# A change to a kernel

A Trainium2 kernel in raw Bass. Each change is traced through the code before it is run; then its result is given, and at the end why.

## The inputs

From the reference program:

~~~python
kernel_name = 'mk_conv_preact_d2_conv_nchw256_r4_45886f'
~~~

The reference program's inputs, by name, type and shape:

~~~text
x: float32 [8, 64, 16, 16]
L0_conv_W_qkv: float32 [256, 64]
L0_conv_b_qkv: float32 [256]
L0_conv_W1: float32 [32, 64]
L0_conv_b1: float32 [32]
L0_conv_W2: float32 [64, 32]
L0_conv_b2: float32 [64]
L0_conv_Wp: float32 [64, 64]
L0_conv_bp: float32 [64]
L1_conv_w_om: float32 [108, 64, 3, 3]
L1_conv_b_om: float32 [108]
L1_conv_w_dcn: float32 [64, 64, 3, 3]
~~~

## The kernel

This version passes the check below. Parts that the changes do not touch are left out, as marked.

~~~python
import concourse.bass as bass
from concourse import mybir
from contextlib import ExitStack
B, C, H, W = 8, 64, 16, 16
HW = H * W
HALVES = 2
J = B // HALVES
P = HALVES * C
N = J * HW
ALL = B * HW
TAPS = 9
PH, PW = H + 2, W + 2
HEADS, HD = 8, 8
SCALE = float(HD) ** -0.5
EPS = 1e-5
GC = 2
DG = 4
CG = C // DG
PAIRS = (TAPS + 1) // 2
OM = 3 * DG * TAPS
ND = DG * TAPS
STACK = 3 * ND
STRIP = 2
# ... lines 24 to 26 left out
ROWS = STRIP + 2 * REACH
QUARTERS = ROWS // 2
SHIFTS = 7
CENTER = SHIFTS // 2
FIRST_ROW = -(1 + REACH) - ROWS * CENTER
SROWS = H + 2 * (1 + REACH)
TROWS = ROWS * (SHIFTS - 1) + SROWS
BANK = 512
HF = HW // 2
CHUNKS = 3
TC = TAPS // CHUNKS
CONV = [0, 1, 2, 3]
TAPSTEPS = 6
POOL_TAPS = 3
STEPS = TAPS
T = B * STEPS
WIDE = QUARTERS * HW
RING = 12
UNITS = T // 2
HX = 6
LEAD = 3
SIDE = STRIPS // 2
SP = STRIP * W
DX = DG * W
# ... lines 51 to 56 left out
MSLOT = 3 * BANK + 3 * HW
# ... lines 58 to 61 left out
PAIRS_AT = {(0, 1): (5, 4), (0, 2): (6, 4), (0, 3): (7, 4), (0, 4): (8, 4),
# ... lines 63 to 73 left out
def seventh(i, m):
    at = i * STEPS + m - 1
# ... lines 76 to 84 left out
def bass_local_attention_then_deformable_conv(nc, x, cf, wom, sel16, rows16, out):
    fp32, bf16, fp16 = mybir.dt.float32, mybir.dt.bfloat16, mybir.dt.float16
# ... lines 87 to 89 left out
    AX = mybir.AxisListType
    KEPT = [("gnp", P), ("gnd", P), ("ident", P), ("wfin", PAIRS * C), ("fold", C), ("bias", 8), ("table", 5)]
    ATTENTION = [("wqkv", 4 * P), ("w1", P), ("w2", P), ("wp", P), ("headsum", 2 * 32)]
    with ExitStack() as ctx:
        def sb(name, shape, dt=fp32):
            return ctx.enter_context(nc.sbuf_tensor(name, shape, dt))
        def sem(name):
            return ctx.enter_context(nc.semaphore(name))
        def views(words, *names):
            out_, at = {}, 0
# ... lines 100 to 104 left out
        kept = sb("kept", [P, sum(n for _, n in KEPT)])
        cst = views(kept, *KEPT)
        gnp, gnd, ident, bias = (cst[k] for k in ("gnp", "gnd", "ident", "bias"))
        bcast = sb("bcast", [P, (2 * DG + 2 * J) * P], fp16)
        by_rows = sb("by_rows", [P, 2 * QUARTERS * P], fp16)
        selx = sb("selx", [STACK + 2, TAPS * P], bf16)
        own = sb("own_group", [P, DG])
        shiftbias = sb("shiftbias", [P, SHIFTS])
        sely = sb("s_sely", [STACK + 2, PAIRS * P], bf16)
        selm = sb("s_selm", [STACK + 2, 3 * P + 3 * C], bf16)
        wa = sb("wa", [P, 3 * C])
# ... lines 116 to 121 stand in the diff
        pair = sb("pair", [P, 4 * J])
        gap2 = sb("gap2", [P, J])
        vareps = sb("vareps", [P, J])
        rstd = sb("rstd", [P, J])
        PAD = J * PH * PW
        vals = sb("vals_attw", [P, 3 * 6 * C])
        cst.update(views(vals, *ATTENTION))
        attw = vals[:, 0:sum(n for _, n in ATTENTION)]
        conv_words = sb("conv_staged", [P, TAPSTEPS * OM + 2 * PAD])
        v = views(conv_words, ("womt", TAPSTEPS * OM), ("dup0", PAD), ("dup1", PAD))
        womt, dup = v["womt"], [v["dup0"], v["dup1"]]
        x_words = sb("x_parts", [P, 2 * N + P + 3 * BANK + BANK])
# ... lines 134 to 140 left out
        prod = smp[:, 0:TAPS * N]
        ATT = [("pooled", N), ("q", N), ("chans", N), ("hidden", N), ("img", PAD), ("kpad", PAD), ("hsum", J * PH * W),
               ("gate", N), ("att", N), ("vpad", PAD), ("dlog", TAPS * HF), ("lmax", HF), ("den", HF)]
        window_words = sb("windows_attention", [P, max(len(PAIRROWS) * P + 2 * MSLOT, sum(n for _, n in ATT))])
        v = views(window_words, *ATT)
        pooled, q, chans, hidden, img, kpad, hsum, gate, att, vpad, dlog, lmax, den = (v[k] for k, _ in ATT)
        v = views(window_words, ("xs", len(PAIRROWS) * P), ("masks", 2 * MSLOT))
        xs, masks = v["xs"], v["masks"]
        INSIDE = (SROWS - 2 * STRIP) * DX
        homes = [smp[:, 0:INSIDE], smp[:, STEPS * WIDE - WIDE:][:, 0:INSIDE], xs[:, len(INNER) * P:][:, 0:INSIDE],
                 x_words[:, N:N + INSIDE]]
# ... lines 152 to 158 stand in the diff
        amax = sb("amax", [OM, len(CONV) + 1])
        far = sb("far", [1, 2])
        choice = sb("choice", [1, 1], i32)
        ybias = sb("ybias", [P, 1])
        x2seq = sb("x2seq", [C, ALL])
        ps = ctx.enter_context(nc.psum_tensor("ps", [P, 8 * BANK], fp32))
        def bank(i, n=1):
            return ps[:, i * BANK:(i + n) * BANK]
        def images(t, w=HW):
            return t[:, :].rearrange("p (j n) -> p j n", j=J)
        def padded(t):
            return t[:, :].rearrange("p (j r c) -> p j r c", j=J, r=PH)
        def shifted(t, tap):
            return padded(t)[:, :, tap // 3:tap // 3 + H, tap % 3:tap % 3 + W]
        def halfimages(ap, c):
            return grid(ap)[:, 2 * c:2 * c + 2]
        def grid(ap):
            return ap.rearrange("p (j r c) -> p j r c", j=J, r=H)
        def group_mask(rows):
            return own[:, :].unsqueeze(1).unsqueeze(3).to_broadcast([P, rows, DG, W])
        def staged_image(j):
            return staged[:, j * SROWS * DX:(j + 1) * SROWS * DX].rearrange("p (r d x) -> p r d x", r=SROWS, d=DG)
        def by_matrix(a, quarter):
            at = a * QUARTERS + quarter
            return by_rows[:, at * P:(at + 1) * P]
# ... lines 184 to 189 stand in the diff
            at = c % 2 * MSLOT
            if k < 3:
                return masks[:, at + k * BANK:at + (k + 1) * BANK]
            return masks[:, at + 3 * BANK + (k - 3) * HW:at + 3 * BANK + (k - 2) * HW]
        def mask_of(i, part):
            c, side_ = divmod(i, 2)
            at = c % 2 * MSLOT
            if part < 2:
                m = masks[:, at:at + 3 * BANK].rearrange("p (k i n) -> p k i n", k=3, i=2)[:, :, side_, part * HF:(part + 1) * HF]
            else:
                m = masks[:, at + 3 * BANK:at + MSLOT].rearrange("p (k i n) -> p k i n", k=3, i=2)[:, :, side_]
            return m.rearrange("p k (s n) -> p s k n", n=SP)
        s_x = [sem("s_x0"), sem("s_x1")]
        s_cst, s_wom, s_sel, s_rows = sem("s_cst"), sem("s_wom"), sem("s_sel"), sem("s_rows")
        s_zero = sem("s_zero")
        s_bn = sem("s_bn")
# ... lines 206 to 215 stand in the diff
        s_x2, s_x2seq = sem("s_x2"), sem("s_x2seq")
        s_tall, s_dup0, s_dup1 = sem("s_tall"), sem("s_dup0"), sem("s_dup1")
        s_conv, s_omraw, s_om, s_parts = (sem(n) for n in ("s_conv", "s_omraw", "s_om", "s_parts"))
        s_stack = {k: [sem(f"s_{k}stack{n}") for n in range(len(CONV))] for k in "xym"}
        s_amaxed = sem("s_amaxed")
        s_amax, s_amaxT, s_choice = sem("s_amax"), sem("s_amaxT"), sem("s_choice")
        s_byrows = sem("s_byrows")
        s_staged, s_ybias, s_shiftbias = sem("s_staged"), sem("s_ybias"), sem("s_shiftbias")
        s_tr, s_xsa, s_xsd = sem("s_tr"), sem("s_xsa"), sem("s_xsd")
        s_mb, s_mask = sem("s_mb"), sem("s_mask")
        s_sely, s_absy, s_hiy, s_uy, s_loy = (sem(n) for n in ("s_sely", "s_absy", "s_hiy", "s_uy", "s_loy"))
        s_selx, s_absx, s_hatx = (sem(n) for n in ("s_selx", "s_absx", "s_hatx"))
        s_by, s_mult, s_chunk, s_vals, s_fin, s_acc = (sem(n) for n in (
            "s_by", "s_mult", "s_chunk", "s_vals", "s_fin", "s_acc"))
        s_settled = sem("s_settled")
        s_half, s_y, s_out = sem("s_half"), sem("s_y"), sem("s_out")
        PER = {s_selx: UNITS, s_absx: UNITS, s_hatx: UNITS, s_by: T, s_mult: T, s_chunk: CHUNK * B, s_vals: VALS * B, s_fin: B,
               s_acc: B, s_half: B, s_sely: 3 * B, s_absy: 3 * B, s_hiy: 3 * B, s_uy: 2 * 3 * B, s_loy: 3 * B,
               s_mb: SLICES * len(CONV), s_mask: SLICES * len(CONV), s_tr: groups(None), s_xsa: (groups(None) + 1) // 2,
               s_xsd: groups(None) // 2}
        FEWER = {s_tr: 4, s_xsa: 2, s_xsd: 2}
        def reach(eng, signal, n, it):
            if not isinstance(it, int):
                eng.wait_ge(signal, it * PER[signal] - FEWER.get(signal, 0) + n)
            elif n > 0:
                eng.wait_ge(signal, n)
# ... lines 242 to 251 stand in the diff
            for c in range(2):
                sp.dma_start(xin[:, c * BANK:(c + 1) * BANK], x[:, c * BANK:(c + 1) * BANK]).then_inc(s_x[c], 16)
            sp.dma_start(bcast[:, 2 * DG * P:], sel16["bcast"][:, 3 * DG * P:]).then_inc(s_bcast, 16)
            sp.dma_start(womt[:, :], wom).then_inc(s_wom, 16)
            sp.dma_start(selx[:, :].bitcast(u16), sel16["selx"]).then_inc(s_selxd, 16)
            sp.dma_start(bcast[:, 0:2 * DG * P], sel16["bcast"][:, DG * P:3 * DG * P]).then_inc(s_byd, 16)
            sp.dma_start(sely[:, :].bitcast(u16), sel16["sely"]).then_inc(s_sel, 16)
            for k in range(3):
                for a in range(2):
                    sp.dma_start(selm[:, k * P + a * C:k * P + (a + 1) * C].bitcast(u16).rearrange("p (d c) -> p d c", d=DG),
                                 mask_columns(sel16["selm"], 3 * a + k)).then_inc(s_sel, 16)
                sp.dma_start(selm[:, 3 * P + k * C:3 * P + (k + 1) * C].bitcast(u16).rearrange("p (d c) -> p d c", d=DG),
# ... lines 264 to 277 left out
            for i in range(B):
                sp.wait_ge(s_y, i + 1)
                sp.dma_start(in_order(out, i), result[:, i * HW:(i + 1) * HW]).then_inc(s_out, 16)
# ... lines 281 to 283 left out
            with sp.If(passes > 1):
                for i in range(B):
                    sp.wait_ge(s_y, B + i + 1)
                    sp.dma_start(in_order(out, i), result[:, i * HW:(i + 1) * HW]).then_inc(s_out, 16)
                sp.wait_ge(s_out, 2 * 16 * B)
        @block.gpsimd
        def _(pool):
            nc.gpsimd.memset(img[:, :], 0.0).then_inc(s_zero, 1)
            nc.gpsimd.memset(hsum[:, :], 0.0).then_inc(s_zero, 1)
            nc.gpsimd.memset(minushalf[:, :], -0.5).then_inc(s_zero, 1)
            nc.gpsimd.memset(kpad[:, :], 0.0).then_inc(s_zero, 1)
            nc.gpsimd.memset(vpad[:, :], 0.0).then_inc(s_zero, 1)
            nc.gpsimd.memset(wb[:, :], 0.0).then_inc(s_wzero, 1)
            nc.gpsimd.memset(dup[0], 0.0).then_inc(s_zero, 1)
            nc.gpsimd.memset(dup[1], 0.0).then_inc(s_zero, 1)
# ... lines 299 to 311 stand in the diff
                dst = by_rows[:, a * QUARTERS * P:(a + 1) * QUARTERS * P].rearrange("p (r d x) -> p r d x", r=ROWS, d=DG)
                nc.gpsimd.tensor_copy(dst, src).then_inc(s_byrows, 1)
            pool.wait_ge(s_ev, 8)
            for t in range(2):
                pool.wait_ge(s_pbcopy, t + 1)
                nc.gpsimd.tensor_tensor(grid(prod[:, t * N:(t + 1) * N]), grid(prod[:, t * N:(t + 1) * N]),
# ... lines 318 to 324 stand in the diff
            nc.gpsimd.tensor_tensor(rstd[:, :], vareps[:, :], minushalf[:, :], ALU.pow).then_inc(s_rstd, 1)
            def stage(j, shift):
                rows = images(tall)[:, j, bass.ds(shift * (ROWS * W), SROWS * W)].rearrange("p (r x) -> p r x", r=SROWS)
                nc.gpsimd.tensor_tensor(staged_image(j), rows.unsqueeze(2).to_broadcast([P, SROWS, DG, W]), group_mask(SROWS),
                                        ALU.mult).then_inc(s_staged, 1)
            def low_y(i, e, it):
                k, w = 3 * i + e, YW[e]
                d = disty[C:P, k % 2 * BANK:k % 2 * BANK + w]
                hi = haty[i % 2][C:P, e * BANK:e * BANK + w]
# ... lines 334 to 338 left out
                nc.gpsimd.tensor_scalar(d, d, -1.0, 1.0, ALU.add, ALU.mult).then_inc(s_uy, 1)
                reach(pool, s_uy, 2 * k + 2, it)
                nc.gpsimd.tensor_tensor(hi, d, hi, ALU.add).then_inc(s_loy, 1)
# ... lines 342 to 357 left out
                    sampling(it)
        @block.scalar
        def _(act):
            act.dma_start(kept[:, :], cf[:, 0:kept.shape[1]]).then_inc(s_kept, 16)
            act.dma_start(attw, cf[:, kept.shape[1]:]).then_inc(s_cst, 16)
            act.wait_ge(s_kept, 16)
            act.wait_ge(s_zero, 5)
            nc.scalar.copy(by_tap[:, :].rearrange("p (a d c) -> p a d c", a=2, d=DG),
                           ident.rearrange("p (d a c) -> p a d c", a=2, d=DG)).then_inc(s_perm, 1)
# ... lines 367 to 374 stand in the diff
            nc.scalar.copy(wa3[lower, 1], swapped[lower, 0]).then_inc(s_wfin, 1)
            nc.scalar.copy(wa3[upper, 0:3:2], straight[upper, 1:3]).then_inc(s_wfin, 1)
            nc.scalar.copy(wa3[upper, 1], swapped[upper, 2]).then_inc(s_wfin, 1)
            nc.scalar.copy(wb3[lower, 0:3:2, 0], straight[lower, 3:5]).then_inc(s_wfin, 1)
# ... lines 379 to 416 stand in the diff
            nc.scalar.copy(shifted(dup[1], 4)[0:C], source).then_inc(s_dup1, 1)
            nc.scalar.copy(shifted(dup[1], 3)[C:P], source).then_inc(s_dup1, 1)
            def offsets(n):
                act.wait_ge(s_conv, n + 1)
                if n >= 2:
                    act.wait_ge(s_amaxed, n - 1)
                o = om[:, n % 2 * BANK:(n % 2 + 1) * BANK]
                nc.scalar.activation(o, bank(4 + n % 2 * 2)[0:OM], ACT.Identity, bias=bias[0:OM, 7:8]).then_inc(s_omraw, 1)
                act.wait_ge(s_omraw, n + 1)
                nc.scalar.activation(o[0:ND], o[0:ND], ACT.Tanh, scale=0.5).then_inc(s_om, 1)
            def window_out(g, it, src):
                reach(act, s_tr, g + 1, it)
                nc.scalar.copy(xs[:, g * BANK:(g + 1) * BANK], bank(src)).then_inc(s_xsa, 1)
            def mask_out(c, k, it):
# ... lines 431 to 433 left out
                nc.scalar.copy(mask_slice(c, k), bank(7)[:, 0:BANK if k < 3 else HW]).then_inc(s_mask, 1)
            def distance_y(i, e, it):
# ... lines 436 to 439 left out
                if isinstance(it, int):
                    nc.scalar.activation(d, bank(7)[:, 0:w], ACT.Abs).then_inc(s_absy, 1)
                else:
                    nc.scalar.activation(d, bank(7)[:, 0:w], ACT.Abs, bias=ybias[:, :]).then_inc(s_absy, 1)
                reach(act, s_absy, k + 1, it)
                reach(act, s_by, STEPS * (i - 1), it)
                nc.scalar.activation(haty[i % 2][:, e * BANK:e * BANK + w], d, ACT.Relu, bias=1.0,
                                     scale=-1.0).then_inc(s_hiy, 1)
            def hat_x(v, it):
# ... lines 449 to 451 left out
                nc.scalar.activation(h, bank(5), ACT.Abs).then_inc(s_absx, 1)
                reach(act, s_absx, v + 1, it)
                nc.scalar.activation(h, h, ACT.Relu, bias=1.0, scale=-1.0).then_inc(s_hatx, 1)
# ... lines 455 to 472 left out
            for i in range(3):
                act.dma_start(stack["x"][i * ND:(i + 1) * ND, 0:BANK], parts[2 * ND:3 * ND, 0, i]).then_inc(s_stack["x"][0], 16)
# ... lines 475 to 496 left out
        def _(dve):
            chain = [0]
            def link(ins):
                chain[0] += 1
                ins.then_inc(s_dve, 1)
                dve.wait_ge(s_dve, chain[0])
            def norm_stats(src, j):
                for i in (j, j + 1):
                    nc.vector.bn_stats(halfstat[:, 6 * i:6 * i + 6], src[:, i * HW:(i + 1) * HW]).then_inc(s_bn, 1)
# ... lines 506 to 509 left out
            def norm(src, n):
# ... lines 511 to 515 left out
                nc.vector.scalar_tensor_tensor(vareps[:, :], gap2[:, :], EPS, var, ALU.add, ALU.add).then_inc(s_eps, 1)
# ... lines 517 to 524 left out
            dve.wait_ge(s_zero, 2)
            norm(xin, 1)
            for j in range(J):
                ins = normalise(shifted(img, 4)[:, j], xin, j)
            link(ins)
            for c in range(2):
                im = padded(img)[:, 2 * c:2 * c + 2]
                hs = hsum[:, :].rearrange("p (j r c) -> p j r c", j=J, r=PH)[:, 2 * c:2 * c + 2]
                mid = hs[:, :, 1:H + 1, :]
                po = halfimages(pooled[:, :], c)
                link(nc.vector.tensor_tensor(mid, im[:, :, 1:H + 1, 0:W], im[:, :, 1:H + 1, 1:W + 1], ALU.add))
                link(nc.vector.tensor_tensor(mid, mid, im[:, :, 1:H + 1, 2:W + 2], ALU.add))
                link(nc.vector.tensor_tensor(po, hs[:, :, 0:H, :], hs[:, :, 1:H + 1, :], ALU.add))
                nc.vector.tensor_tensor(po, po, hs[:, :, 2:H + 2, :], ALU.add).then_inc(s_pool, 1)
            dve.wait_ge(s_kept, 16)
            nc.vector.tensor_reduce(own[:, :], ident.rearrange("p (h d c) -> p d h c", h=HALVES, d=DG), AX.XY,
                                    ALU.add).then_inc(s_own, 1)
# ... lines 542 to 552 stand in the diff
            d3 = dlog[:, :].rearrange("p (t n) -> p t n", t=TAPS)
            link(nc.vector.tensor_reduce(lmax[:, :], logits.rearrange("p t n -> p n t"), AX.X, ALU.max))
            for k in range(CHUNKS):
# ... lines 556 to 587 stand in the diff
                nc.vector.tensor_tensor(att[:, cols], bank(2 + c), gate[:, cols], ALU.mult).then_inc(s_attn, 1)
            for c in range(2):
                cols = slice(c * BANK, (c + 1) * BANK)
                dve.wait_ge(s_proj, c + 1)
                nc.vector.scalar_tensor_tensor(x2[:, cols], bank(c), bias[:, 6:7], xin[:, cols], ALU.add,
                                               ALU.add).then_inc(s_x2, 1)
            for c in range(2):
# ... lines 595 to 607 stand in the diff
            def stage(j):
                dve.wait_ge(s_tall, j + 1)
                rows = images(tall)[:, j, (ROWS * CENTER + STRIP) * W:(ROWS * CENTER + SROWS - STRIP) * W]
                rows = rows.rearrange("p (r x) -> p r x", x=W).unsqueeze(2).to_broadcast([P, SROWS - 2 * STRIP, DG, W])
                nc.vector.tensor_tensor(homes[j].rearrange("p (r d x) -> p r d x", d=DG, x=W), rows,
                                        group_mask(SROWS - 2 * STRIP), ALU.mult).then_inc(s_staged, 1)
            dve.wait_ge(s_own, 1)
            for j in range(2):
                stage(j)
            dve.wait_ge(s_x2seq, 16 * HALVES)
            dve.wait_ge(s_dup0, 2)
            def offset_part(n, step):
# ... lines 620 to 631 left out
                elif step == 3:
                    nc.vector.tensor_tensor(part[2], rest, part[1], ALU.subtract).then_inc(s_parts, 1)
# ... lines 634 to 636 left out
            def window_out(g, it, src):
                reach(dve, s_tr, g + 1, it)
                nc.vector.tensor_copy(xs[:, g * BANK:(g + 1) * BANK], bank(src)).then_inc(s_xsd, 1)
            def multiply(t, it):
# ... lines 641 to 649 left out
                rows = bank(t % 2 * 2, 2)[:, 0:WIDE].rearrange("p (q n) -> p q n", n=HW)
                cols = hx[:, t // 2 % HX * BANK + t % 2 * HW:][:, 0:HW]
                nc.vector.tensor_tensor(pairs, rows, cols.unsqueeze(1).to_broadcast([P, QUARTERS, HW]),
                                        ALU.mult).then_inc(s_mult, 1)
            def values(i, part, it):
# ... lines 655 to 661 left out
                sums = bank(6 if part == 1 else 4)[:, 0:w].rearrange("p (s k n) -> p s k n", k=3, n=SP)
                dst = vals[:, part * w:(part + 1) * w].rearrange("p (s k n) -> p s k n", k=3, n=SP)
                nc.vector.tensor_tensor(dst, sums, mask_of(i, part), ALU.mult).then_inc(s_vals, 1)
            def accumulate(i, it):
# ... lines 666 to 671 left out
                else:
                    nc.vector.tensor_tensor(a, lower, a, ALU.add).then_inc(s_half, 1)
                    reach(dve, s_half, i + 1, it)
                nc.vector.tensor_tensor(a, upper, a, ALU.add).then_inc(s_acc, 1)
            def finish(i, n):
                if n == 1:
                    dve.wait_ge(s_acc, i + 1)
                nc.vector.scalar_tensor_tensor(result[:, i * HW:(i + 1) * HW], acc[:, i * HW:(i + 1) * HW], 0.0,
                                               in_order(x2seq, i), ALU.max, ALU.add).then_inc(s_y, 1)
            def farthest():
# ... lines 682 to 685 left out
                nc.vector.tensor_scalar(choice[0:1, 0:1], far[0:1, 1:2], 1.0, None, ALU.add).then_inc(s_choice, 1)
# ... lines 687 to 743 left out
        def _(pe):
            def pair_stats(n):
                pe.wait_ge(s_stats, n * J)
                nc.tensor.matmul(bank(7)[:, 0:2 * J], gnp, meanvar[:, :], start=True, stop=True)
                nc.tensor.matmul(bank(7)[:, 2 * J:4 * J], gnd, meanvar[:, :], start=True, stop=True).then_inc(s_pair, 1)
            def dense(dst, w, src, c, signal):
                nc.tensor.matmul(bank(dst + c), w, src[:, c * BANK:(c + 1) * BANK], start=True, stop=True).then_inc(signal, 1)
            def keep_warm(products):
                for _ in range(products):
                    nc.tensor.matmul(bank(3), ident, kept[:, 0:BANK], start=True, stop=True)
# ... lines 754 to 770 stand in the diff
                else:
                    pe.wait_ge(s_prodpool, n)
                for part in range(2):
                    for j in (2 * c, 2 * c + 1):
                        ins = nc.tensor.matmul(ps[32 * j:32 * j + 32, t * HF:(t + 1) * HF],
                                               cst["headsum"][:, 32 * part:32 * part + 32],
                                               prod[:, t * N + j * HW + part * HF:][:, 0:HF], start=(part == 0),
                                               stop=(part == 1), skip_group_check=True)
                ins.then_inc(s_log, 1)
            mine = TAPS - POOL_TAPS
            for c in range(2):
                for k in range(POOL_TAPS):
# ... lines 783 to 800 stand in the diff
                    ins = nc.tensor.matmul(bank(2 + c), ident, prod[:, t * N + c * BANK:][:, 0:BANK],
# ... lines 802 to 824 stand in the diff
                dense(0, cst["wp"], att, c, s_proj)
            keep_warm(2)
            pair_stats(2)
            keep_warm(4)
            def convolve(n, k):
                h, j = n // 2, n % 2 * 2
                ky, single = divmod(k, 2)
                if k == 0:
                    if h == 0:
                        pe.wait_ge(s_dup0, n + 1)
# ... lines 835 to 838 left out
                ins = nc.tensor.matmul(bank(4 + n % 2 * 2)[0:OM], womt[:, k * OM:(k + 1) * OM],
                                       shifted(dup[h], 3 * ky + 2 * single)[:, j:j + 2], start=(k == 0),
                                       stop=(k == TAPSTEPS - 1))
                if k == TAPSTEPS - 1:
                    ins.then_inc(s_conv, 1)
            def windows(g, it, dst):
                settled(pe, it)
                for k in range(4):
                    j, odd, m = PAIRROWS[4 * g + k]
                    if isinstance(it, int):
                        at = (STRIP * (m - 1) + odd) * DX
                        rows = homes[j][:, at:at + STRIP * DX]
                    else:
                        at = (j * SROWS + STRIP * m + odd) * DX
                        rows = staged[:, at:at + STRIP * DX]
                    ins = nc.tensor.transpose(bank(dst)[:, k * P:(k + 1) * P], rows, ident)
                ins.then_inc(s_tr, 1)
# ... lines 856 to 860 left out
            def spread_mask(c, k, it):
# ... lines 862 to 864 left out
                if k < 3:
                    nc.tensor.matmul(bank(7), selm[:, k * P:(k + 1) * P], src, start=True, stop=True).then_inc(s_mb, 1)
                    return
                w = selm[:, 3 * P + (k - 3) * C:3 * P + (k - 2) * C]
                for half in range(2):
                    ins = nc.tensor.matmul(bank(7)[half * C:(half + 1) * C, 0:HW], w,
                                           src.rearrange("p (i h n) -> p h i n", i=2, h=2)[:, half], start=True, stop=True)
                ins.then_inc(s_mb, 1)
            def select_y(i, e, it):
                if isinstance(it, int) and e == 0 and i % 2 == 0:
                    pe.wait_ge(s_stack["y"][i // 2], 16 * 3)
                for k in range(YW[e] // HW):
                    p = 2 * e + k
                    ins = nc.tensor.matmul(bank(7)[:, k * HW:(k + 1) * HW], sely[:, p * P:(p + 1) * P],
                                           stack["y"][:, i * HW:(i + 1) * HW], start=True, stop=True)
                ins.then_inc(s_sely, 1)
            def select_x(v, it):
# ... lines 882 to 884 left out
                for k in range(2):
                    i, tap = divmod(2 * v + k, STEPS)
                    ins = nc.tensor.matmul(bank(5)[:, k * HW:(k + 1) * HW], selx[:, tap * P:(tap + 1) * P],
                                           stack["x"][:, i * HW:(i + 1) * HW], start=True, stop=True)
                ins.then_inc(s_selx, 1)
            def spread_y(t, it):
# ... lines 891 to 895 left out
                for k in range(QUARTERS):
                    at = t % 2 * 2 * BANK + k * HW
                    ins = nc.tensor.matmul(ps[:, at:at + HW], by_matrix(a, QUARTERS - 1 - k),
                                           haty[i % 2][:, p * HW:(p + 1) * HW], start=True, stop=True)
                ins.then_inc(s_by, 1)
# ... lines 901 to 910 left out
            def product(i, ki, m, side, dst, start, stop):
                first, strips = strips_with(m, side)
                rows, inner = pair_of_rows(i, ki, m)
                at = (first - side * SIDE) * 3 * SP
# ... lines 915 to 919 left out
            def products(i, tiles, dst, part, it):
                lists = [needed(i, ki, side, it) for ki, side in tiles]
                for m in range(part * 3, part * 3 + 3):
                    for n, (ki, side) in enumerate(tiles):
                        at = side * SIDE + m
                        if at in lists[n]:
                            ins = product(i, ki, at, side, dst[n * C:(n + 1) * C], at == lists[n][0], at == lists[n][-1])
                if part:
                    ins.then_inc(s_chunk, 1)
# ... lines 929 to 940 left out
            def final(i, it):
# ... lines 942 to 948 left out
                def below(h, kj, top, stop=False):
                    at = (2 * kj + top) * C
# ... lines 951 to 964 left out
            def sampling(it):
                for t in range(T):
# ... lines 967 to 992 left out
                    if (i, m) in PAIRS_AT and isinstance(it, int):
                        g, dst = PAIRS_AT[i, m]
# ... lines 995 to 1040 left out
            pe.wait_ge(s_wfin, 8)
# ... lines 1042 to 1061 left out
def _layout(a):
# ... lines 1063 to 1068 left out
    def rows(v):
# ... lines 1070 to 1075 left out
    spread = np.zeros((J, 2, HALVES * HEADS, J, 2, P))
# ... lines 1077 to 1082 left out
    wfin = np.zeros((DG, 2, CG, PAIRS, C), np.float32)
# ... lines 1084 to 1091 left out
    bias = np.stack([rows(bq[:, t]) for t in range(4)] + [
# ... lines 1093 to 1153 left out
~~~

## The check

Each version is built for the chip and then run in the instruction-level simulator with its race detector on. The run must end, and the outputs must be finite and agree with the reference within bounds. A version can fail by a data race, a semaphore race, a deadlock, NaN or inf, wrong values, a read of memory that it has not written, or a refusal by the build. The simulator fills memory that was never written with NaN and refuses most reads of bytes that still belong to an earlier tile.

## Change 1, to the kernel above

~~~diff
--- before.py
+++ after.py
@@ -116,6 +116,8 @@
         wb = sb("wb", [P, 6 * C])
         by_tap = sb("by_tap", [P, P])
         b2half = sb("b2half", [P, 1])
+        threehalf = sb("threehalf", [P, 1])
+        cross = sb("cross", [P, C], fp16)
         minushalf = sb("minushalf", [P, J])
         halfstat = sb("halfstat", [P, 6 * J])
         meanvar = sb("meanvar", [P, 2 * J])
@@ -152,7 +154,7 @@
         hx = sb("hx_selx", [P, HX * BANK])
         haty2 = sb("haty", [P, 2 * PAIRS * HW], fp16)
         haty = [haty2[:, k * PAIRS * HW:(k + 1) * PAIRS * HW] for k in range(2)]
-        phi, plo = haty2[:, 0:TAPS * HF], haty2[:, TAPS * HF:2 * TAPS * HF]
+        halves = [haty2[:, k * PAIRS * HW:(k + 1) * PAIRS * HW] for k in range(2)]
         disty = sb("disty", [P, 2 * BANK])
         tall = sb("tall", [P, J * TROWS * W])
         stack = {k: sb(f"stack_{k}", [STACK + 2, ALL], bf16) for k in "xym"}
@@ -184,6 +186,8 @@
         def in_order(t, i):
             h, j = divmod(i, J)
             return t[:, (j * HALVES + h) * HW:(j * HALVES + h + 1) * HW]
+        def parts_at(c):
+            return [slice(0, C), slice(C, P)][::1 - 2 * c]
         def mask_columns(t, tap):
             return t[:, tap // 2 * P:(tap // 2 + 1) * P].rearrange("p (d e c) -> p e d c", d=DG, e=2)[:, tap % 2]
         def mask_slice(c, k):
@@ -206,10 +210,11 @@
         s_kept, s_bcast, s_byd, s_selxd, s_own = sem("s_kept"), sem("s_bcast"), sem("s_byd"), sem("s_selxd"), sem("s_own")
         s_perm, s_wtap, s_wzero, s_wfin = sem("s_perm"), sem("s_wtap"), sem("s_wzero"), sem("s_wfin")
         s_stats, s_pair, s_eps, s_rstd = sem("s_stats"), sem("s_pair"), sem("s_eps"), sem("s_rstd")
-        s_pool, s_qkv, s_ev, s_chans = sem("s_pool"), sem("s_qkv"), sem("s_ev"), sem("s_chans")
-        s_up, s_hid, s_down, s_gate = sem("s_up"), sem("s_hid"), sem("s_down"), sem("s_gate")
-        s_prod, s_prodpool, s_log, s_dlog, s_exp, s_prob, s_hi, s_lo = (sem(n) for n in (
-            "s_prod", "s_prodpool", "s_log", "s_dlog", "s_exp", "s_prob", "s_hi", "s_lo"))
+        s_pool, s_qkv, s_qps, s_ev, s_chans = (sem(n) for n in ("s_pool", "s_qkv", "s_qps", "s_ev", "s_chans"))
+        s_up, s_hid, s_down, s_tanh, s_gate = (sem(n) for n in ("s_up", "s_hid", "s_down", "s_tanh", "s_gate"))
+        s_prod, s_prodpool, s_log, s_dlog, s_exp, s_hi, s_lo = (sem(n) for n in (
+            "s_prod", "s_prodpool", "s_log", "s_dlog", "s_exp", "s_hi", "s_lo"))
+        s_stacked, s_den, s_recip, s_rhi, s_rlo = (sem(n) for n in ("s_stacked", "s_den", "s_recip", "s_rhi", "s_rlo"))
         s_pb, s_pv, s_pbcopy, s_pvpool, s_pvsum, s_att, s_attn, s_proj = (sem(n) for n in (
             "s_pb", "s_pv", "s_pbcopy", "s_pvpool", "s_pvsum", "s_att", "s_attn", "s_proj"))
         s_dve = sem("s_dve")
@@ -242,10 +247,13 @@
         def settled(eng, it):
             if not isinstance(it, int):
                 eng.sem_inc(s_settled, 1)
-        QKV = [(0, 0), (1, 0), (0, 1), (1, 1), (3, 0), (3, 1), (2, 0), (2, 1)]
-        QK = 4
-        BORDER = [2, 0, 3, 1] + list(range(4, TAPS))
-        PB = [4, 6, 0]
+        QKV = [(0, 0), (1, 0), (3, 0), (0, 1), (1, 1), (2, 0), (3, 1), (2, 1)]
+        QKV_BANK = [6, 4, 3, 7, 5, 4, 6, 5]
+        K_OUT, Q_OUT, CHANS_OUT, V_OUT = [1, 3], [2, 4], [5, 7], [6, 8]
+        RECIP = TAPS
+        BORDER = [2, 0, 3, 1, 4, 5, 6, 7, RECIP, 8]
+        PB = [4, 0, 6]
+        PV = {t: n + 1 for n, t in enumerate(t for t in BORDER if t > 1)}
         block = ctx.enter_context(nc.Block())
         @block.sync
         def _(sp):
@@ -299,13 +307,17 @@
             pool.wait_ge(s_zero, 7)
             pool.wait_ge(s_eps, 1)
             nc.gpsimd.tensor_tensor(rstd[:, :], vareps[:, :], minushalf[:, :], ALU.pow).then_inc(s_rstd, 1)
-            pool.wait_ge(s_pool, 2)
-            nc.gpsimd.memset(tall[:, :], 0.0).then_inc(s_zero, 1)
-            for c in range(2):
-                pool.wait_ge(s_ev, 2 + 2 * c)
+            pool.wait_ge(s_kept, 16)
+            nc.gpsimd.tensor_tensor(cross[:, :], ident[:, 0:C], ident[:, C:P], ALU.add).then_inc(s_stacked, 1)
+            pool.wait_ge(s_bcast, 16)
+            nc.gpsimd.tensor_tensor(bcast[:, 2 * DG * P:(2 * DG + J) * P], bcast[:, 2 * DG * P:(2 * DG + J) * P],
+                                    bcast[:, (2 * DG + J) * P:], ALU.add).then_inc(s_stacked, 1)
+            for c in range(2):
+                pool.wait_ge(s_ev, Q_OUT[c])
                 for t in range(TAPS - POOL_TAPS, TAPS):
                     nc.gpsimd.tensor_tensor(halfimages(prod[:, t * N:(t + 1) * N], c), halfimages(q[:, :], c),
                                             shifted(kpad, t)[:, 2 * c:2 * c + 2], ALU.mult).then_inc(s_prodpool, 1)
+            nc.gpsimd.memset(tall[:, :], 0.0).then_inc(s_zero, 1)
             pool.wait_ge(s_byd, 16)
             for a in range(2):
                 src = bcast[:, 0:2 * DG * P].rearrange("p (d a r x) -> p a r d x", d=DG, a=2, r=WROWS)[:, a, 0:ROWS]
@@ -318,7 +330,7 @@
                                         shifted(vpad, t), ALU.mult).then_inc(s_pvpool, 1)
             pool.wait_ge(s_pvpool, 2)
             nc.gpsimd.tensor_tensor(prod[:, 0:N], prod[:, 0:N], prod[:, N:2 * N], ALU.add).then_inc(s_pvpool, 1)
-            pool.wait_ge(s_pv, 6)
+            pool.wait_ge(s_pv, PV[7])
             nc.gpsimd.tensor_tensor(prod[:, 6 * N:7 * N], prod[:, 6 * N:7 * N], prod[:, 7 * N:8 * N],
                                     ALU.add).then_inc(s_pvpool, 1)
             pool.wait_ge(s_eps, 2)
@@ -367,8 +379,8 @@
             act.wait_ge(s_wtap, 1)
             act.wait_ge(s_wzero, 1)
             lower, upper = slice(0, C), slice(C, P)
-            straight = bank(5)[:, 0:PAIRS * C].rearrange("p (k o) -> p k o", o=C)
-            swapped = bank(6)[:, 0:PAIRS * C].rearrange("p (k o) -> p k o", o=C)
+            straight = bank(1)[:, 0:PAIRS * C].rearrange("p (k o) -> p k o", o=C)
+            swapped = bank(2)[:, 0:PAIRS * C].rearrange("p (k o) -> p k o", o=C)
             wa3 = wa[:, :].rearrange("p (k o) -> p k o", o=C)
             wb3 = wb[:, :].rearrange("p (k h o) -> p k h o", k=3, h=2)
             nc.scalar.copy(wa3[lower, 0:3:2], straight[lower, 0:2]).then_inc(s_wfin, 1)
@@ -379,38 +391,57 @@
             nc.scalar.copy(wb3[lower, 1, 0], swapped[lower, 3]).then_inc(s_wfin, 1)
             nc.scalar.copy(wb3[upper, 0:3:2, 1], swapped[upper, 3:5]).then_inc(s_wfin, 1)
             nc.scalar.copy(wb3[upper, 1, 1], straight[upper, 3]).then_inc(s_wfin, 1)
+            def out_of_q(c):
+                act.wait_ge(s_qkv, 3 * c + 1)
+                nc.scalar.activation(bank(6 + c), bank(6 + c), ACT.Identity, bias=bias[:, 0:1],
+                                     scale=1.0 / TAPS).then_inc(s_qps, 1)
+                out_of_qkv(3 * c + 1)
+                act.wait_ge(s_qps, c + 1)
+                nc.scalar.copy(q[:, c * BANK:(c + 1) * BANK], bank(6 + c)).then_inc(s_ev, 1)
             def out_of_qkv(n):
                 t, c = QKV[n]
-                dst = {0: halfimages(q[:, :], c), 1: shifted(kpad, 4)[:, 2 * c:2 * c + 2],
-                       2: shifted(vpad, 4)[:, 2 * c:2 * c + 2], 3: halfimages(chans[:, :], c)}[t]
+                dst = {1: shifted(kpad, 4)[:, 2 * c:2 * c + 2], 2: shifted(vpad, 4)[:, 2 * c:2 * c + 2],
+                       3: halfimages(chans[:, :], c)}[t]
                 act.wait_ge(s_qkv, n + 1)
-                nc.scalar.activation(dst, bank(2 * t + c).rearrange("p (j r c) -> p j r c", j=2, r=H), ACT.Identity,
+                nc.scalar.activation(dst, bank(QKV_BANK[n]).rearrange("p (j r c) -> p j r c", j=2, r=H), ACT.Identity,
                                      bias=bias[:, t:t + 1], scale=1.0 / TAPS).then_inc(s_ev, 1)
-            for n in range(QK + 2):
+            for c in range(2):
+                out_of_q(c)
+            for n in (2, 5, 6):
                 out_of_qkv(n)
             for k in range(CHUNKS):
                 act.wait_ge(s_dlog, k + 1)
-                e = dlog[:, k * TC * HF:(k + 1) * TC * HF]
-                nc.scalar.activation(e, e, ACT.Exp, scale=SCALE).then_inc(s_exp, 1)
-            for n in range(QK + 2, len(QKV)):
-                out_of_qkv(n)
+                cols = slice(k * TC * HF, (k + 1) * TC * HF)
+                nc.scalar.activation(dlog[:, cols], dlog[:, cols], ACT.Exp, scale=SCALE).then_inc(s_exp, 1)
+                act.wait_ge(s_exp, k + 1)
+                for c in range(2):
+                    high, _ = parts_at(c)
+                    nc.scalar.copy(halves[c][high, cols], dlog[high, cols]).then_inc(s_hi, 1)
+                if k == 0:
+                    out_of_qkv(7)
             for c in range(2):
                 act.wait_ge(s_up, c + 1)
-                nc.scalar.activation(hidden[:, c * BANK:(c + 1) * BANK], bank(6 + c), ACT.Relu,
+                nc.scalar.activation(hidden[:, c * BANK:(c + 1) * BANK], bank(3 - c), ACT.Relu,
                                      bias=bias[:, 4:5]).then_inc(s_hid, 1)
-            act.wait_ge(s_chans, 1)
-            for c in range(2):
-                act.wait_ge(s_down, c + 1)
-                nc.scalar.activation(gate[:, c * BANK:(c + 1) * BANK], bank(6 + c), ACT.Tanh, bias=b2half[:, :],
-                                     scale=0.5).then_inc(s_gate, 1)
-            for k in range(CHUNKS):
-                act.wait_ge(s_prob, k + 1)
-                cols = slice(k * TC * HF, (k + 1) * TC * HF)
-                nc.scalar.copy(phi[:, cols], dlog[:, cols]).then_inc(s_hi, 1)
-            for n in range(2):
+            def spread_out(n):
                 pos = BORDER.index(n)
                 act.wait_ge(s_pb, pos + 1)
                 nc.scalar.copy(prod[:, n * N:(n + 1) * N], bank(PB[pos % 3], 2)).then_inc(s_pbcopy, 1)
+            spread_out(0)
+            act.wait_ge(s_chans, 2)
+            for c in range(2):
+                act.wait_ge(s_down, c + 1)
+                nc.scalar.activation(gate[:, c * BANK:(c + 1) * BANK], bank(3 - c), ACT.Tanh, bias=b2half[:, :],
+                                     scale=0.5).then_inc(s_tanh, 1)
+            spread_out(1)
+            for c in range(2):
+                act.wait_ge(s_tanh, c + 1)
+                nc.scalar.activation(gate[:, c * BANK:(c + 1) * BANK], gate[:, c * BANK:(c + 1) * BANK], ACT.Identity,
+                                     bias=threehalf[:, :], scale=0.5).then_inc(s_gate, 1)
+            act.wait_ge(s_recip, 1)
+            for c in range(2):
+                high, _ = parts_at(c)
+                nc.scalar.copy(halves[c][high, TAPS * HF:], den[high]).then_inc(s_rhi, 1)
             act.wait_ge(s_tall, J)
             act.wait_ge(s_zero, 7)
             source = images(tall)[C:P, :, -FIRST_ROW * W:(-FIRST_ROW + H) * W].rearrange("p j (r c) -> p j r c", r=H)
@@ -542,11 +573,14 @@
             for n in range(1, SHIFTS):
                 shift = n - 1 + n // (CENTER + 1)
                 nc.vector.memset(shiftbias[:, n:n + 1], -float(ROWS * (shift - CENTER))).then_inc(s_shiftbias, 1)
+            nc.vector.memset(threehalf[:, :], 1.5).then_inc(s_chans, 1)
             nc.vector.tensor_scalar(b2half[:, :], bias[:, 5:6], 0.5, None, ALU.mult).then_inc(s_chans, 1)
             for c in range(2):
-                dve.wait_ge(s_ev, 2 + 2 * c)
+                dve.wait_ge(s_qps, c + 1)
+                dve.wait_ge(s_ev, K_OUT[c])
                 for t in range(TAPS - POOL_TAPS):
-                    nc.vector.tensor_tensor(halfimages(prod[:, t * N:(t + 1) * N], c), halfimages(q[:, :], c),
+                    nc.vector.tensor_tensor(halfimages(prod[:, t * N:(t + 1) * N], c),
+                                            bank(6 + c).rearrange("p (j r c) -> p j r c", j=2, r=H),
                                             shifted(kpad, t)[:, 2 * c:2 * c + 2], ALU.mult).then_inc(s_prod, 1)
             dve.wait_ge(s_log, 2 * TAPS)
             logits = ps[:, 0:TAPS * HF].rearrange("p (t n) -> p t n", t=TAPS)
@@ -556,32 +590,46 @@
                 taps = slice(k * TC, (k + 1) * TC)
                 nc.vector.tensor_tensor(d3[:, taps], logits[:, taps], lmax[:, :].unsqueeze(1).to_broadcast([P, TC, HF]),
                                         ALU.subtract).then_inc(s_dlog, 1)
-            dve.wait_ge(s_exp, CHUNKS)
-            link(nc.vector.tensor_reduce(den[:, :], d3.rearrange("p t n -> p n t"), AX.X, ALU.add))
-            link(nc.vector.reciprocal(den[:, :], den[:, :]))
             for k in range(CHUNKS):
-                taps = slice(k * TC, (k + 1) * TC)
-                nc.vector.tensor_tensor(d3[:, taps], d3[:, taps], den[:, :].unsqueeze(1).to_broadcast([P, TC, HF]),
-                                        ALU.mult).then_inc(s_prob, 1)
-            for k in range(CHUNKS):
-                dve.wait_ge(s_hi, k + 1)
+                dve.wait_ge(s_exp, k + 1)
                 cols = slice(k * TC * HF, (k + 1) * TC * HF)
-                dve.wait_ge(s_prob, k + 1)
-                nc.vector.tensor_tensor(plo[:, cols], dlog[:, cols], phi[:, cols], ALU.subtract).then_inc(s_lo, 1)
-            dve.wait_ge(s_ev, 8)
-            def pv_sum(a, b, n):
-                dve.wait_ge(s_pv, n)
-                nc.vector.tensor_tensor(prod[:, a * N:(a + 1) * N], prod[:, a * N:(a + 1) * N],
-                                        prod[:, b * N:(b + 1) * N], ALU.add).then_inc(s_pvsum, 1)
-            for t in range(2, TAPS):
+                for c in range(2):
+                    high, low_ = parts_at(c)
+                    dve.wait_ge(s_hi, 2 * k + c + 1)
+                    nc.vector.tensor_tensor(halves[c][low_, cols], dlog[high, cols], halves[c][high, cols],
+                                            ALU.subtract).then_inc(s_lo, 1)
+            dve.wait_ge(s_ev, len(QKV))
+            def pv_product(t):
                 pos = BORDER.index(t)
                 dve.wait_ge(s_pb, pos + 1)
                 nc.vector.tensor_tensor(grid(prod[:, t * N:(t + 1) * N]), grid(bank(PB[pos % 3], 2)),
                                         shifted(vpad, t), ALU.mult).then_inc(s_pv, 1)
-                if t in (3, 5):
-                    pv_sum(t - 1, t, t - 1)
+            def pv_sum(a, b):
+                dve.wait_ge(s_pv, PV[b])
+                nc.vector.tensor_tensor(prod[:, a * N:(a + 1) * N], prod[:, a * N:(a + 1) * N],
+                                        prod[:, b * N:(b + 1) * N], ALU.add).then_inc(s_pvsum, 1)
+            pv_product(2)
+            pv_product(3)
+            pv_sum(2, 3)
+            pv_product(4)
+            pv_product(5)
+            dve.wait_ge(s_den, 1)
+            nc.vector.reciprocal(den[:, :], bank(2)[:, 0:HF]).then_inc(s_recip, 1)
+            pv_sum(4, 5)
+            dve.wait_ge(s_recip, 1)
+            for c in range(2):
+                high, low_ = parts_at(c)
+                dve.wait_ge(s_rhi, c + 1)
+                nc.vector.tensor_tensor(halves[c][low_, TAPS * HF:], den[high], halves[c][high, TAPS * HF:],
+                                        ALU.subtract).then_inc(s_rlo, 1)
+            pv_product(6)
+            pv_product(7)
+            pos = BORDER.index(RECIP)
+            dve.wait_ge(s_pb, pos + 1)
             dve.wait_ge(s_gate, 2)
-            link(nc.vector.tensor_scalar(gate[:, :], gate[:, :], 0.5, 1.5, ALU.mult, ALU.add))
+            nc.vector.tensor_tensor(gate[:, :], bank(PB[pos % 3], 2), gate[:, :], ALU.mult).then_inc(s_pv, 1)
+            pv_product(8)
+            dve.wait_ge(s_pv, PV[RECIP])
             for c in range(2):
                 dve.wait_ge(s_att, c + 1)
                 cols = slice(c * BANK, (c + 1) * BANK)
@@ -595,13 +643,13 @@
                 dve.wait_ge(s_x2, c + 1)
                 norm_stats(x2, 2 * c)
             norm(x2, 2)
-            dve.wait_ge(s_zero, 8)
             low = slice(0, C)
             for part in range(2):
                 for j in (2 * part, 2 * part + 1):
                     normalise(shifted(dup[0], 4)[low, j], x2, j, low)
                     ins = normalise(shifted(dup[0], 3)[C:P, j], x2, j, low)
                 ins.then_inc(s_dup0, 1)
+            dve.wait_ge(s_zero, 8)
             for j in range(J):
                 normalise(tall[:, :].rearrange("p (j r c) -> p j r c", j=J, r=TROWS)[
                     :, j, -FIRST_ROW:-FIRST_ROW + H, :], x2, j).then_inc(s_tall, 1)
@@ -754,17 +802,19 @@
             pe.wait_ge(s_kept, 16)
             pair_stats(1)
             pe.wait_ge(s_perm, 1)
-            nc.tensor.matmul(bank(5)[:, 0:PAIRS * C], by_tap[:, :], cst["wfin"], start=True, stop=True)
-            nc.tensor.matmul(bank(6)[0:C, 0:PAIRS * C], by_tap[:, C:P], cst["wfin"], start=True, stop=True)
-            nc.tensor.matmul(bank(6)[C:P, 0:PAIRS * C], by_tap[:, 0:C], cst["wfin"], start=True, stop=True).then_inc(s_wtap, 1)
+            nc.tensor.matmul(bank(1)[:, 0:PAIRS * C], by_tap[:, :], cst["wfin"], start=True, stop=True)
+            nc.tensor.matmul(bank(2)[0:C, 0:PAIRS * C], by_tap[:, C:P], cst["wfin"], start=True, stop=True)
+            nc.tensor.matmul(bank(2)[C:P, 0:PAIRS * C], by_tap[:, 0:C], cst["wfin"], start=True, stop=True).then_inc(s_wtap, 1)
             keep_warm(2)
             pe.wait_ge(s_cst, 16)
-            def qkv(t, c):
+            def qkv(n):
+                t, c = QKV[n]
                 pe.wait_ge(s_pool, c + 1)
-                dense(2 * t, cst["wqkv"][:, t * P:(t + 1) * P], pooled, c, s_qkv)
-            for t, c in QKV[:QK]:
-                qkv(t, c)
-            pe.wait_ge(s_ev, QK)
+                nc.tensor.matmul(bank(QKV_BANK[n]), cst["wqkv"][:, t * P:(t + 1) * P], pooled[:, c * BANK:(c + 1) * BANK],
+                                 start=True, stop=True).then_inc(s_qkv, 1)
+            for n in range(5):
+                qkv(n)
+            pe.wait_ge(s_wfin, 8)
             def logits(t, c, n):
                 if t < TAPS - POOL_TAPS:
                     pe.wait_ge(s_prod, n)
@@ -783,18 +833,20 @@
                     logits(2 * k, c, c * mine + 2 * k + 1)
                     logits(2 * k + 1, c, c * mine + 2 * k + 2)
                     logits(mine + k, c, c * POOL_TAPS + k + 1)
-            for t, c in QKV[QK:]:
-                qkv(t, c)
-            for c in range(2):
-                pe.wait_ge(s_ev, QK + 1 + c)
-                dense(6, cst["w1"], chans, c, s_up)
-            for c in range(2):
-                pe.wait_ge(s_hid, c + 1)
-                dense(6, cst["w2"], hidden, c, s_down)
-            keep_warm(2)
+            pe.wait_ge(s_ev, K_OUT[1])
+            qkv(5)
+            pe.wait_ge(s_prod, 2 * mine)
+            pe.wait_ge(s_ev, Q_OUT[1])
+            qkv(6)
+            qkv(7)
+            for c in range(2):
+                pe.wait_ge(s_ev, CHANS_OUT[c])
+                if c:
+                    pe.wait_ge(s_dlog, CHUNKS)
+                nc.tensor.matmul(bank(3 - c), cst["w1"], chans[:, c * BANK:(c + 1) * BANK], start=True,
+                                 stop=True).then_inc(s_up, 1)
             pe.wait_ge(s_ev, len(QKV))
-            pe.wait_ge(s_gate, 2)
-            pe.wait_ge(s_bcast, 16)
+            pe.wait_ge(s_stacked, 2)
             def pv_total(t, signal, count):
                 pe.wait_ge(signal, count)
                 for c in range(2):
@@ -802,23 +854,48 @@
                                            start=(t == 2), stop=(t == 6))
                     if t == 6:
                         ins.then_inc(s_att, 1)
-            for pos, t in enumerate(BORDER):
-                pe.wait_ge(s_lo, t // TC + 1)
+            def spread(t):
+                pos = BORDER.index(t)
+                if t == RECIP:
+                    pe.wait_ge(s_rlo, 2)
+                else:
+                    pe.wait_ge(s_lo, 2 * (t // TC + 1))
                 if pos >= 3:
                     before = BORDER[pos - 3]
                     if before < 2:
                         pe.wait_ge(s_pbcopy, before + 1)
                     else:
-                        pe.wait_ge(s_pv, before - 1)
+                        pe.wait_ge(s_pv, PV[before])
                 for i in range(2 * J):
-                    c = (2 * DG + i) * P
-                    for prob in (phi, plo):
-                        ins = nc.tensor.matmul(ps[:, PB[pos % 3] * BANK + i * HF:][:, 0:HF], bcast[:, c:c + P],
-                                               prob[:, t * HF:(t + 1) * HF], start=(prob is phi), stop=(prob is plo))
+                    at = (2 * DG + i % J) * P
+                    ins = nc.tensor.matmul(ps[:, PB[pos % 3] * BANK + i * HF:][:, 0:HF], bcast[:, at:at + P],
+                                           halves[i // J][:, t * HF:(t + 1) * HF], start=True, stop=True)
                 ins.then_inc(s_pb, 1)
-                if pos == 6:
-                    pv_total(2, s_pvsum, 1)
-            for sums in ((4, s_pvsum, 2), (0, s_pvpool, 3), (8, s_pv, 7), (6, s_pvpool, 4)):
+            spread(2)
+            spread(0)
+            spread(3)
+            for c in range(2):
+                pe.wait_ge(s_hid, c + 1)
+                nc.tensor.matmul(bank(3 - c), cst["w2"], hidden[:, c * BANK:(c + 1) * BANK], start=True,
+                                 stop=True).then_inc(s_down, 1)
+            spread(1)
+            spread(4)
+            spread(5)
+            pe.wait_ge(s_tanh, 2)
+            for c in range(2):
+                rows = slice(c * C, (c + 1) * C)
+                for t in range(TAPS):
+                    ins = nc.tensor.matmul(bank(2)[rows, 0:HF], cross[:, :], halves[c][:, t * HF:(t + 1) * HF], start=(t == 0),
+                                           stop=(t == TAPS - 1))
+            ins.then_inc(s_den, 1)
+            spread(6)
+            spread(7)
+            pe.wait_ge(s_recip, 1)
+            pv_total(2, s_pvsum, 1)
+            spread(RECIP)
+            pv_total(4, s_pvsum, 2)
+            spread(8)
+            for sums in ((0, s_pvpool, 3), (8, s_pv, PV[8]), (6, s_pvpool, 4)):
                 pv_total(*sums)
             for c in range(2):
                 pe.wait_ge(s_attn, c + 1)
~~~

### Trace

1. Hunks in order.
- Allocates `threehalf` [128,1] and `cross` [128,64] fp16.
- Replaces `phi`/`plo` with two `halves` of 1280 columns.
- Adds `parts_at`.
- Semaphores: adds `s_qps`, `s_tanh`, `s_stacked`, `s_den`, `s_recip`, `s_rhi`, `s_rlo`; drops `s_prob`.
- New tables `QKV`, `QKV_BANK`, `K_OUT`, `Q_OUT`, `CHANS_OUT`, `BORDER`, `PB`, `PV`.
- Pool: builds `cross`, folds `bcast`, moves the `tall` memset, waits on `PV[7]`.
- ACT: wfin copies from banks 1 and 2; q rewritten in place in PSUM; splits into `halves`; MLP in banks 3 and 2; gate in two steps.
- DVE: q read from banks 6/7; low parts; reciprocal; gate product; `s_zero` 8 wait moved.
- PE: new banks and order, `spread`, den matmuls.

2. QKV numbering. n0 q0→6, n1 k0→4, n2 chans0→3, n3 q1→7, n4 k1→5, n5 v0→4, n6 chans1→6, n7 v1→5. ACT increments `s_ev`: k0=1, q0=2, k1=3, q1=4, chans0=5, v0=6, chans1=7, v1=8. `K_OUT`, `Q_OUT` and `CHANS_OUT` agree.

3. Bank reuse during QKV.
- n3 enters bank 7, which held `pair_stats(1)`. `pe.wait_ge(s_pool, c + 1)` comes after the normalisation that used those statistics.
- `keep_warm` and n2 both write bank 3 on PE, in order.
- n5 in bank 4 waits `s_ev` 3, beyond k0's 1.
- n6 in bank 6 waits `s_prod` 12 and `s_ev` 4, so DVE and ACT reads of q0 are over. n7 in bank 5 needs k1 read, `s_ev` 3, covered by 4.
- Logits use columns 0 to 1151, banks 0 to 2. The wfin data in 1 and 2 is released by `pe.wait_ge(s_wfin, 8)`.

4. Does the direct read of q race? ACT writes bank 6+c with `s_qps`; DVE waits `s_qps` c+1 and `s_ev` 1 or 3 for kpad. The write is ordered. But ACT's `nc.scalar.copy(q[...], bank(6 + c))` gives `s_ev` 2 or 4, and DVE starts at 1 or 3, so ACT and DVE may read one bank together. The Trainium skill's PSUM page says such read-read pairs raise `PSUM_COLLISION` on silicon. The bytes are not changed by either party; only a checker that counts two reads as a bank conflict would object. This stays open as the main risk.

5. Operands: the products take one PSUM and one SBUF input, as do the gate product and `pv_product`. ACT writes fp32 to PSUM. Pool touches only SBUF. All are legal.

6. Pool. `cross` waits `s_kept`; the fold waits `s_bcast` 16. Columns 8P..12P gain 12P..16P. PE waits `s_stacked` 2. `q` is waited through `Q_OUT` 2 and 4. Growth in SBUF is a few hundred bytes at most; the total cannot be formed from printed lines.

7. Layout of halves. `parts_at(0)` gives high 0:64, low 64:128; `parts_at(1)` reverses them. Logit rows are 32j plus 16·part plus head, so matrix i selects rows 16i to 16i+15 by the shape of `spread`; the filling lines are left out. Folded matrix i%4 selects rows 16(i%4) and 64+16(i%4). For i=0..3 `halves[0]` there holds high and low of the wanted row. For i=4..7 `halves[1]` holds low in the lower and high in the upper rows. Both sum to the wanted value. Slot 9 occupies 1152:1280, within 1280. DVE's two inputs start on one partition, and only the output starts 64 away.

8. Exponentials. ACT waits `s_exp` k+1 before copying, then `s_hi` is 2k+1, 2k+2; DVE waits `2 * k + c + 1`. `s_lo` ends at 6. `out_of_qkv(7)` sits after chunk 0 and needs n7, which PE issues once logits and q are finished. No cycle.

9. MLP. `w1` c=0 enters bank 3 after `s_ev` 5, when chans0 is out. c=1 enters bank 2 after `s_dlog` 3, when the logits are consumed. `w2` waits `s_hid` for each bank. `s_chans` 2 covers both `threehalf` and `b2half`. The gate is 0.5·tanh+1.5, with `s_tanh` between the two writes. Same value as before.

10. Spreads. Order 2,0,3,1,4,5,6,7,9,8 on banks 4,0,6,4,0,6,4,0,6,4. `PV`: 2→1, 3→2, 4→3, 5→4, 6→5, 7→6, 9→7, 8→8, matching the DVE order. First users: bank 4/5 after `s_ev` 8, bank 0/1 after `s_dlog` 3, bank 6/7 after chans1 and the q products. Middle: pos 4 waits `s_pbcopy` 1, pos 6 waits 2. Last: pos 9 waits `s_pv` 5 for tap 6.

11. Does den read taps 6 to 8 too early? By then `spread(5)` waited only `s_lo` 4. `spread(1)` at pos 3 waited `s_pv` 1, the increment of `pv_product(2)`, issued on DVE after all six low writes. VectorE is strict FIFO, and a held next op starts only once the pipe empties, per the skill's VectorE page, so its completion implies theirs. ACT's high copies precede those through `s_hi`. Closed.

12. Den value. `cross[p,m]` is 1 where p%64=m, so output row m adds high and low of row m, over nine taps, in separate quadrants for c=0 and 1; the second `start` does not clear the first. Bank 2 is free by `s_tanh` 2. The reciprocal lies between 1/9 and 1, safe for fp16 pairs.

13. Cycle around the reciprocal: PE `s_den` → DVE `s_recip` → ACT `s_rhi` → DVE `s_rlo` → PE `spread(RECIP)`. ACT reaches it after `spread_out(1)`, which needs `s_pb` 4, before den. DVE's `pv_sum(4, 5)` needs only `s_pv` 4. `pv_total(2)` overwrites bank 2 after `s_recip`. DVE's gate product needs `s_pb` 9 and `s_gate` 2, both available. No cycle.

14. Totals: 2+3, 4+5, 0+1, 8, 6+7, starting at 2 and stopping at 6. Pool waits `s_pv` 6 for 6 and 7. `att` waits `s_pv` 7 for the new gate. `pair_stats(2)` in bank 7 follows `s_attn`, past the reciprocal read.

15. Moved `s_zero` 8: does DVE write `dup[0]` before its memset is known complete? Pool waits `s_zero` 7, then issues work ending in `s_prodpool`; PE's logits wait for that and DVE waits `s_log` 18. All seven memsets precede. `tall` still waits 8.

16. Forecast: counts, banks and algebra close. The riskiest new access is the concurrent read of bank 6+c by ACT and DVE; the write before it is closed by `dve.wait_ge(s_qps, c + 1)`, and two reads leave the data intact. A pass is expected, a reported bank conflict being the chief alternative.

Verdict before the run: it passes the check (chance of passing: 73 in 100).

### Result

The version failed with a data race.

~~~text
PsumBankConflict: PSUM bank conflict (core 0): DVE READ(ps) and the earlier Activation READ(ps) both use PSUM bank 6, partitions 0-31, and nothing orders them: the earlier instruction is Activation instruction #14 and engine DVE is only synchronized with Activation instructions through #13.
Prior Instruction I-761 : ACT TensorCopy wait:S[s_qps]>=1 out=[dt.float32@windows_attention_set+1024:[[15360, 128], [1, 512]]] in=[dt.float32@ps_set+3072:[[4096, 128], [1, 512]]]  update:S[s_ev]++1
Current Instruction I-1938 : DVE TensorTensor wait:S[s_ev]>=1 out=[dt.float32@smp_prod_set:[[9216, 128], [1, 512]]] in=[dt.float32@ps_set+3072:[[4096, 128], [1, 512]], dt.float32@windows_attention_set+5392:[[15360, 128], [324, 2], [18, 16], [1, 16]]] op=AluOpType.mult  update:S[s_prod]++1
~~~

## Trying a fix

Step 4 found this fault: Prior I-761 is the ACT copy of bank 6 into `q`, and current I-1938 is the first DVE product, whose `s_ev` wait of 1, `K_OUT[0]`, covers only k0. Waiting for `Q_OUT[c]` orders both banks, 6 and 7.

~~~diff
--- before.py
+++ after.py
@@ -578,5 +578,5 @@
             for c in range(2):
                 dve.wait_ge(s_qps, c + 1)
-                dve.wait_ge(s_ev, K_OUT[c])
+                dve.wait_ge(s_ev, Q_OUT[c])
                 for t in range(TAPS - POOL_TAPS):
                     nc.vector.tensor_tensor(halfimages(prod[:, t * N:(t + 1) * N], c),
~~~

DVE now waits for `s_ev` 2 and 4, which follow both the padded k write and the q copy on ACT, so neither bank 6 nor bank 7 has two readers. ACT needs nothing from DVE before those increments, so no cycle forms. No count or space changes. The bank handovers of the spreads, the MLP and the denominator were recounted and hold. Left-out lines and the reordered later waits remain the risk of a hidden second fault. Chance of passing: 85 in 100.

The patched version passed the check.

The pass confirms that waiting for `Q_OUT[c]` cures the reported conflict; the patched version was not run on a chip. The direct PSUM read stays, while DVE's products no longer overlap the q copy. Copying q before `out_of_qkv(3 * c + 1)`, with both tables adjusted and both DVE and Pool waiting for `K_OUT[c]`, would also do. The forecast's "ACT needs nothing from DVE before those increments" is false: ACT waits `s_qkv`, whose matmuls follow `pe.wait_ge(s_pool, c + 1)`, and DVE makes `s_pool` before this wait.

## Why change 1 failed

The rule, in the message and on the Trainium skill's PSUM page: two engines may not access one bank and 32-partition quadrant together, two reads included. Before the change DVE's products read `q` from SBUF, after `s_ev` 2 or 4, and no PSUM bank. A chip can be harmed: the page measures ScalarE-read with VectorE-read raising `PSUM_COLLISION`, status 1004, with colliding readers mostly getting wrong data.

The trace in hindsight. Step 4 found the exact pair, then set it aside: "The bytes are not changed by either party; only a checker that counts two reads as a bank conflict would object." Step 16 repeated "two reads leave the data intact" and forecast a pass. Both assumed that unchanged stored bytes make the reads safe, though the PSUM page that step 4 cited says colliding reads return wrong data. `K_OUT` = [1, 3] beside `Q_OUT` = [2, 4] already showed the missing order, so the finding decided the case before the run.

Step 11's conclusion holds for this check. No printed wait for `s_lo` 6 precedes the den matmuls, but PE waits for increments of later DVE instructions, and the check passed the patched version, which keeps this order. Only the appeal to the pipe drain is weak: the Trainium skill's VectorE page says that the drain is not a data-visibility fence, so it does not carry the claim by itself.

To carry over. When a change makes a second engine read a PSUM bank in place, check that each access of the other engine to that bank and quadrant, reads as well as writes, is ordered before or after the new read; read against read is a conflict and not a harmless overlap.
